# A change to a kernel

A Trainium2 kernel in Tile. Each change is traced through the code before it is run; then its result is given, and at the end why.

## The inputs

From the reference program:

~~~python
kernel_name = 'mk_xattn_ffn_d2_seqx_r4_7c2863'
~~~

The reference program's inputs, by name, type and shape:

~~~text
x: float32 [8, 256, 256]
ctx_768: float32 [8, 256, 192]
mask_BxS2_bf1: bool [8, 256]
L0_xattn_Wq: float32 [256, 256]
L0_xattn_Wk: float32 [192, 256]
L0_xattn_Wv: float32 [192, 256]
L0_xattn_Wo: float32 [256, 256]
L0_ffn_norm_gamma: float32 [256]
L0_ffn_slot_norm_gamma: float32 [256]
L0_ffn_slot_embeds: float32 [8, 128, 256]
L0_ffn_w1: float32 [8, 256, 1024]
L0_ffn_b1: float32 [8, 1024]
L0_ffn_w2: float32 [8, 1024, 256]
L0_ffn_b2: float32 [8, 256]
L1_xattn_w_q: float32 [256, 1024]
L1_xattn_w_k: float32 [192, 1024]
L1_xattn_w_v: float32 [192, 1024]
L1_xattn_w_out: float32 [1024, 256]
L1_xattn_b_out: float32 [256]
L1_ffn_W_r: float32 [256, 256]
L1_ffn_W_k: float32 [256, 256]
L1_ffn_W_v: float32 [256, 256]
L1_ffn_mu_r: float32 [256]
L1_ffn_mu_k: float32 [256]
~~~

## The kernel

This version passes the check below. Parts that the changes do not touch are left out, as marked.

~~~python
from contextlib import ExitStack
import concourse.bass as bass
import concourse.tile as tile
from concourse import mybir
from concourse.masks import make_identity
from concourse._compat import with_exitstack
F32 = mybir.dt.float32
U8 = mybir.dt.uint8
AF = mybir.ActivationFunctionType
ALU = mybir.AluOpType
AX = mybir.AxisListType
P = 128
B, S, D, C = 8, 256, 256, 192
NT = B * S // P
H = 16
HD0, HD1 = 16, 64
DA = H * HD1
E, SL, HID = 8, 128, 1024
BIG = float(2.0**100)
EPS = 1e-5
def run_grouped(steps, background, pieces, order, size=2):
    background = list(background)
    groups = [steps[i : i + size] for i in range(0, len(steps), size)]
    depth = max(len(s) for s in steps)
    for n in range(len(groups) + depth - 1):
        for k in order:
            if k is None:
                for piece in background[:pieces]:
                    piece()
                background = background[pieces:]
            elif 0 <= n - k < len(groups):
                for step in groups[n - k]:
                    if k < len(step) and step[k] is not None:
                        step[k]()
    for piece in background:
        piece()
def run_pipeline(steps, background=(), per_tick=1):
    background = list(background)
    depth = max(len(s) for s in steps)
    for n in range(len(steps) + depth - 1):
        for k in range(depth):
            i = n - k
            if 0 <= i < len(steps) and k < len(steps[i]) and steps[i][k] is not None:
                steps[i][k]()
        for _ in range(per_tick):
            if background:
                background.pop(0)()
    for piece in background:
        piece()
@with_exitstack
def kernel_body(ctx: ExitStack, tc: tile.TileContext, a: dict, out: bass.AP):
    nc = tc.nc
# ... lines 53 to 59 stand in the diff
        tc.keep_in_program_order(nc.tensor.transpose(out, in_, ident))
# ... lines 61 to 71 stand in the diff
    ident = const.tile([P, P], F32, name="ident")
    gam = const.tile([P, 2], F32, name="gam")
    sgam = const.tile([P, 2], F32, name="sgam")
    b1 = const.tile([P, E, HID // P], F32, name="b1")
    anyk = const.tile([P, B], F32, name="anyk")
    epsb = const.tile([P, 1], F32, name="epsb")
    make_identity(nc, ident)
    nc.gpsimd.memset(epsb, EPS)
    def load_x(p):
        nc.sync.dma_start(
            x_sb[:, 4 * p : 4 * p + 4, :],
            a["x"][512 * p : 512 * (p + 1), :].rearrange("(t p) d -> p t d", p=P),
        )
    def ln_half(half, name):
        mv = stat.tile([P, 8, 2], F32, tag="mv", name=f"mv_{name}")
        for i in range(8):
            st = stat.tile([P, 6], F32, tag="bst", bufs=4, name=f"bst_{name}_{i}")
            nc.vector.bn_stats(st, x_sb[:, half * 8 + i, :])
            nc.vector.bn_aggr(mv[:, i, :], st)
        rstd = stat.tile([P, 8], F32, tag="rstd", name=f"rstd_{name}")
        nc.scalar.activation(rstd, mv[:, :, 1], AF.Sqrt, bias=epsb)
        nc.vector.reciprocal(rstd, rstd)
        return mv, rstd
    def ln_pair(p, name):
        mv = stat.tile([P, 4, 2], F32, tag="mvp", bufs=4, name=f"mvp_{name}")
        for i in range(4):
            st = stat.tile([P, 6], F32, tag="bst", bufs=4, name=f"bst_{name}_{i}")
            nc.vector.bn_stats(st, x_sb[:, 4 * p + i, :])
            nc.vector.bn_aggr(mv[:, i, :], st)
        rstd = stat.tile([P, 4], F32, tag="rstdp", bufs=4, name=f"rstdp_{name}")
        nc.scalar.activation(rstd, mv[:, :, 1], AF.Sqrt, bias=epsb)
        nc.vector.reciprocal(rstd, rstd)
        return mv, rstd
    def normed(b, mv, scl, name, of=8):
        xh = work.tile([P, 2, D], F32, tag="xh", bufs=3, name=f"xh_{name}_{b}")
        for t in range(2):
            i = (2 * b + t) % of
            nc.vector.tensor_scalar(
                xh[:, t, :],
                x_sb[:, 2 * b + t, :],
                mv[:, i, 0:1],
                scl[:, i : i + 1],
                ALU.subtract,
                ALU.mult,
            )
        return xh
    def transposed(xh, name, turn=None):
        pt = ps_mm(f"pt_{name}")
        for c in range(2):
            for t in range(2):
                (turn or free_transpose)(
                    pt[:, c * 256 + t * P : c * 256 + (t + 1) * P],
                    xh[:, t, c * P : (c + 1) * P])
        return pt.rearrange("p (c n) -> p c n", c=2)
    moe_stats = {}
    moe_pool = ExitStack()
    snT = moe_pool.enter_context(tc.tile_pool(name="snp", bufs=1)).tile(
        [P, 2, E * SL], F32, name="snT"
    )
# ... lines 131 to 142 stand in the diff
        maskb = w0.tile([P, B * S], U8, name="maskb")
        nc.scalar.dma_start(maskb, a["mask"].partition_broadcast(P))
        wq = w0.tile([P, 2, 512], F32, name="wq")
        nc.scalar.dma_start(wq, a["wq0"].rearrange("(c p) f -> p c f", p=P))
        cq = w0.tile([P, 1], F32, name="cq")
        nc.scalar.dma_start(cq, a["cq"])
# ... lines 149 to 166 stand in the diff
        nc.vector.tensor_reduce(
            anyk, maskb.rearrange("p (b k) -> p b k", b=B), AX.X, ALU.max
        )
        ssq = stat.tile([P, E], F32, tag="ssq", bufs=1, name="ssq")
        def slot_sum(e):
            sq = work.tile([P, 2, D], F32, tag="xh", bufs=3, name=f"sq_{e}")
            nc.vector.tensor_tensor(sq[:, 0, :], se[:, e, :], se[:, e, :], ALU.mult)
            nc.vector.tensor_reduce(ssq[:, e : e + 1], sq[:, 0, :], AX.X, ALU.add)
        def slot_scale():
            nc.scalar.activation(ssq, ssq, AF.Sqrt)
            nc.vector.tensor_scalar(ssq, ssq, 1e-12, None, ALU.max)
            nc.vector.reciprocal(ssq, ssq)
            nc.vector.tensor_scalar(ssq, ssq, 16.0, None, ALU.mult)
        def slot_piece(e2):
            sn = work.tile([P, 2, D], F32, tag="xh", bufs=3, name=f"sn_{e2}")
            for t in range(2):
                e = 2 * e2 + t
                nc.vector.tensor_scalar(
                    sn[:, t, :], se[:, e, :], ssq[:, e : e + 1], None, ALU.mult
                )
            pt = transposed(sn, f"sn_{e2}", transpose)
            for c in range(2):
                nc.vector.tensor_scalar(
                    snT[:, c, e2 * 256 : (e2 + 1) * 256],
                    pt[:, c, :],
                    sgam[:, c : c + 1],
# ... lines 193 to 406 stand in the diff
        def routing(g):
            CT = pm.tile([P, 2, E, S], F32, tag="CT", bufs=2, name=f"CT_{g}")
            rzn = stat.tile([P, 4], F32, tag="rzn", bufs=2, name=f"rzn_{g}")
            slots = [
                pm.tile([P, 2, 2, SL], F32, tag="se", bufs=18, name=f"slots_{g}_{e}")
                for e in range(E)
            ]
            mv, rstd = moe_stats[g]
            scl = stat.tile([P, 4], F32, tag="scl", bufs=2, name=f"scl_{g}")
            def scales():
                nc.vector.tensor_tensor(scl, rstd, rstd, ALU.mult)
                nc.vector.tensor_tensor(scl, scl, mv[:, :, 1], ALU.mult)
                nc.scalar.activation(scl, scl, AF.Sqrt, scale=float(D))
                nc.vector.tensor_scalar(scl, scl, 1e-12, None, ALU.max)
                nc.vector.reciprocal(scl, scl)
                nc.vector.scalar_tensor_tensor(scl, scl, 16.0, rstd, ALU.mult, ALU.mult)
            steps = []
            for bl in range(2):
                b = 2 * g + bl
                st = {}
                def prepare(b=b, st=st):
                    st["xh"] = normed(b, mv, scl, "moe", of=4)
                    pt = transposed(st["xh"], f"xm_{b}")
                    xnT = pm.tile([P, 2, S], F32, tag="xnT", name=f"xnT_{b}")
                    for c in range(2):
                        nc.vector.tensor_scalar(
                            xnT[:, c, :], pt[:, c, :], gam[:, c : c + 1], None, ALU.mult
                        )
                    st["xnT"] = xnT
                def by_token(t, b=b, bl=bl, st=st):
                    pl = ps_big(f"ln_{b}_{t}")
                    for m in range(2):
                        for c in range(2):
                            nc.tensor.matmul(
                                pl[:, m * 512 : (m + 1) * 512],
                                lhsT=st["xnT"][:, c, t * P : (t + 1) * P],
# ... lines 443 to 446 left out
                    nm = stat.tile([P, 4], F32, tag="nm", bufs=4, name=f"nmn_{b}_{t}")
                    nc.vector.tensor_reduce(nm[:, 0:1], pl, AX.X, ALU.max, negate=True)
                    en = pm.tile([P, 1024], F32, tag="em", bufs=4, name=f"en_{b}_{t}")
                    z = stat.tile([P, 4], F32, tag="zm", bufs=4, name=f"zn_{b}_{t}")
                    nc.scalar.activation(
                        en, pl, AF.Exp, bias=nm[:, 0:1], accum_out=z[:, 0:1]
                    )
                    nc.vector.reciprocal(rzn[:, 2 * bl + t : 2 * bl + t + 1], z[:, 0:1])
                    st[f"en{t}"] = en
                    for m in range(2):
                        lg = pm.tile([P, 512], F32, tag="lg", bufs=6, name=f"lg_{b}_{t}_{m}")
                        nc.vector.tensor_copy(lg, pl[:, m * 512 : (m + 1) * 512])
                        st[f"lg{t}{m}"] = lg
                def turn_token(t, b=b, bl=bl, st=st):
                    for m in range(2):
                        pt = ps_mm(f"ptn_{b}_{t}_{m}")
                        for i in range(4):
                            e = 4 * m + i
                            nc.tensor.transpose(
                                pt[:, i * P : (i + 1) * P],
# ... lines 467 to 469 left out
                        nc.vector.tensor_copy(
                            CT[:, bl, 4 * m : 4 * m + 4, t * P : (t + 1) * P],
                            pt.rearrange("p (e n) -> p e n", e=4),
                        )
                def by_slot(q, b=b, st=st):
                    pl = ps_big(f"ls_{b}_{q}").rearrange("p (i n) -> p i n", i=4)
# ... lines 476 to 482 left out
                    nm = stat.tile([P, 4], F32, tag="nm", bufs=4, name=f"nms_{b}_{q}")
                    nc.vector.tensor_reduce(nm, pl, AX.X, ALU.max, negate=True)
                    es = pm.tile([P, 1024], F32, tag="em", bufs=4, name=f"es_{b}_{q}")
                    es = es.rearrange("p (i n) -> p i n", i=4)
                    z = stat.tile([P, 4], F32, tag="zm", bufs=4, name=f"zs_{b}_{q}")
                    for i in range(4):
                        nc.scalar.activation(
                            es[:, i, :],
                            pl[:, i, :],
                            AF.Exp,
                            bias=nm[:, i : i + 1],
                            accum_out=z[:, i : i + 1],
                        )
                    nc.vector.reciprocal(z, z)
                    nc.gpsimd.tensor_tensor(
                        es, es, z.unsqueeze(2).to_broadcast([P, 4, S]), ALU.mult
                    )
                    st[f"es{q}"] = es
                def turn_slot(q, b=b, st=st):
                    dt = pm.tile([P, 2, 512], F32, tag="dt", bufs=2, name=f"dt_{b}_{q}")
                    for t in range(2):
                        pt = ps_mm(f"pts_{b}_{q}_{t}")
                        for i in range(4):
                            nc.tensor.transpose(
                                pt[:, i * P : (i + 1) * P],
# ... lines 508 to 510 left out
                        nc.vector.tensor_copy(dt[:, t, :], pt)
                    st[f"dt{q}"] = dt
                def fill(q, b=b, bl=bl, st=st):
                    for c in range(2):
                        pf = ps_mm(f"pf_{b}_{q}_{c}")
# ... lines 516 to 523 left out
                        for i in range(4):
                            nc.vector.tensor_scalar(
                                slots[4 * q + i][:, c, bl, :],
# ... lines 527 to 529 left out
                                ALU.mult,
                            )
                steps.append([prepare])
                for t in range(2):
                    steps.append([lambda f=by_token, t=t: f(t), lambda f=turn_token, t=t: f(t)])
                for q in range(2):
                    steps.append(
# ... lines 537 to 542 left out
            pieces = [scales]
            depth = max(len(s) for s in steps)
            for n in range(len(steps) + depth - 1):
                for k in range(depth):
                    if 0 <= n - k < len(steps) and k < len(steps[n - k]):
                        pieces.append(steps[n - k][k])
            return pieces, slots, CT, rzn
        late = []
        def experts(g, slots):
            eos, cur = [], {}
            def up(e, hc):
                if hc == 0:
                    w1 = pm.tile([P, 2, HID], F32, tag="w1", name=f"w1_{g}_{e}")
                    nc.sync.dma_start(w1, a["w1"][e].rearrange("(c p) f -> p c f", p=P))
                    w2 = pm.tile([P, HID // P, D], F32, tag="w2", name=f"w2_{g}_{e}")
                    nc.sync.dma_start(w2, a["w2"][e].rearrange("(c p) f -> p c f", p=P))
                    b2 = pm.tile([P, D], F32, tag="b2", name=f"b2_{g}_{e}")
# ... lines 560 to 562 left out
                if hc % 2 == 0:
                    c_["ph"] = ps_mm(f"ph_{g}_{e}_{hc}").rearrange("p (i n) -> p i n", i=2)
# ... lines 565 to 573 left out
                ht = pm.tile([P, 256], F32, tag="ht", bufs=14, name=f"ht_{g}_{e}_{hc}")
                nc.scalar.activation(ht, ph, AF.Gelu, bias=b1[:, e, hc : hc + 1])
                c_["ht"].append(ht)
            def down(e, k):
                c_, b = cur[e], k // 4
                if k == 0:
                    c_["pe"] = ps_o(f"pe_{g}_{e}").rearrange("p (b d) -> p b d", b=2)
# ... lines 581 to 588 left out
                if k == 7:
                    eo = pm.tile([P, 2, D], F32, tag="se", bufs=18, name=f"eo_{g}_{e}")
                    nc.vector.tensor_tensor(
                        eo, c_["pe"], c_["b2"].unsqueeze(1).to_broadcast([P, 2, D]), ALU.add
                    )
                    eos.append(eo)
            def piece(e, hc):
                up(e, hc)
                if late:
                    late.pop(0)()
                if hc == HID // P - 1:
                    late.extend(lambda k=k: down(e, k) for k in range(8))
            return [lambda e=e, hc=hc: piece(e, hc) for e in range(E) for hc in range(8)], eos
        def combine(g, bl, t, eos, CT, rzn):
            pc = ps_mm(f"pc_{g}_{bl}_{t}")
            for e in range(E):
                nc.tensor.matmul(
                    pc[:, :D],
# ... lines 607 to 620 left out
        def finish(g, eos, CT, rzn):
            pieces = [
                lambda bl=bl, t=t: combine(g, bl, t, eos, CT, rzn)
# ... lines 624 to 629 left out
        pieces, slots, CT, rzn = routing(0)
        for piece in pieces:
            piece()
        ending = []
        for g in range(4):
# ... lines 635 to 637 left out
            if g < 3:
                moe_stats[g + 1] = ln_pair(g + 1, f"moe_{g + 1}")
                pieces, slots, CT, rzn = routing(g + 1)
# ... lines 641 to 648 left out
        for piece in late + ending:
# ... lines 650 to 652 left out
    with ExitStack() as l1:
        w1p = l1.enter_context(tc.tile_pool(name="w1p", bufs=1))
        p1 = l1.enter_context(tc.tile_pool(name="p1", bufs=2))
        wq = w1p.tile([P, 2, DA], F32, name="wq1")
        nc.sync.dma_start(wq, a["wq1"].rearrange("(c p) f -> p c f", p=P))
        wk = w1p.tile([P, 2, DA], F32, name="wk1")
        nc.sync.dma_start(wk[:, 0, :], a["wk1"][0:P, :])
        nc.sync.dma_start(wk[0:64, 1, :], a["wk1"][P:C, :])
        wv = w1p.tile([P, 2, DA], F32, name="wv1")
        nc.sync.dma_start(wv[:, 0, :], a["wv1"][0:P, :])
        nc.sync.dma_start(wv[0:64, 1, :], a["wv1"][P:C, :])
        wo = w1p.tile([P, DA // P, D], F32, name="wo1")
# ... lines 665 to 669 left out
        def proj1(b):
            QT = p1.tile([P, 8, S], F32, tag="QT", bufs=2, name=f"QT1_{b}")
            KT = p1.tile([P, 8, S], F32, tag="KT", bufs=2, name=f"KT1_{b}")
            V = p1.tile([P, 2, DA], F32, tag="V", bufs=2, name=f"V1_{b}")
            xT = p1.tile([P, 2, S], F32, tag="xT", bufs=1, name=f"xT1_{b}")
            tok = slice(S * b, S * (b + 1))
            def xt_piece():
                mv, rstd = xat_stats[b // 2]
                pt = transposed(normed(b, mv, rstd, "l1", of=4), f"x1_{b}", transpose)
                nc.vector.tensor_copy(xT, pt)
                for t in range(2):
                    nc.gpsimd.tensor_tensor(
                        x_sb[:, 2 * b + t, :], x_sb[:, 2 * b + t, :], bo, ALU.add
                    )
            def q_piece(t2):
                pq = ps_mm(f"q1_{b}_{t2}").rearrange("p (t n) -> p t n", t=2)
                for i in range(2):
                    t = 2 * t2 + i
                    for c in range(2):
                        matmul(
                            pq[:, i, :],
                            lhsT=wq[:, c, t * P : (t + 1) * P],
                            rhs=xT[:, c, :],
                            start=(c == 0),
                            stop=(c == 1),
                        )
                nc.vector.tensor_scalar(
                    QT[:, 2 * t2 : 2 * t2 + 2, :], pq, HD1**-0.5, None, ALU.mult
                )
            def k_piece(t2):
                pk = ps_mm(f"k1_{b}_{t2}").rearrange("p (t n) -> p t n", t=2)
                for i in range(2):
                    t = 2 * t2 + i
                    matmul(
                        pk[:, i, :],
                        lhsT=wk[:, 0, t * P : (t + 1) * P],
                        rhs=ctx0T[:, tok],
                        start=True,
                        stop=False,
                    )
                    matmul(
                        pk[:, i, :],
                        lhsT=wk[0:65, 1, t * P : (t + 1) * P],
                        rhs=ctx1T[0:65, tok],
                        start=False,
                        stop=True,
                    )
                nc.scalar.copy(KT[:, 2 * t2 : 2 * t2 + 2, :], pk)
            def v_piece(u, m):
                pv = ps_mm(f"v1_{b}_{u}_{m}")
                t0 = S * b + u * P
                cols = slice(m * 512, (m + 1) * 512)
                matmul(
                    pv, lhsT=ctx0T[:, t0 : t0 + P], rhs=wv[:, 0, cols], start=True, stop=False
                )
                matmul(
                    pv, lhsT=ctx1T[0:65, t0 : t0 + P], rhs=wv[0:65, 1, cols], start=False, stop=True
                )
                if m == 0:
                    nc.scalar.copy(V[:, u, cols], pv)
                else:
                    nc.vector.tensor_copy(V[:, u, cols], pv)
            pieces = [xt_piece]
# ... lines 733 to 736 left out
        def steps1(b, QT, KT, V):
            steps = []
            blk = {}
            for t in range(8):
                tag = f"1_{b}_{t}"
                st = {}
                def scores(t=t, tag=tag, st=st):
                    sc = ps_big(f"sc_{tag}").rearrange("p (h q k) -> p h q k", h=2, q=2)
# ... lines 745 to 754 left out
                    nm = stat.tile([P, 2, 2], F32, tag="nm1", bufs=4, name=f"nm_{tag}")
                    nc.vector.tensor_reduce(nm, sc, AX.X, ALU.max, negate=True)
                    ex = p1.tile([P, 2, 2, S], F32, tag="ex", bufs=4, name=f"ex_{tag}")
                    z = stat.tile([P, 2, 2], F32, tag="z1", bufs=4, name=f"z_{tag}")
                    for qb in range(2):
                        for i in range(2):
                            nc.scalar.activation(
# ... lines 762 to 764 left out
                                bias=nm[:, i, qb : qb + 1],
                                accum_out=z[:, i, qb : qb + 1],
                            )
                    st["ex"], st["z"] = ex, z
                def norm(tag=tag, st=st):
                    rz = stat.tile([P, 2, 2], F32, tag="rz1", bufs=4, name=f"rz_{tag}")
                    nc.vector.reciprocal(rz, st["z"])
                    ex = st["ex"].rearrange("p h q k -> p (h q) k")
# ... lines 773 to 778 left out
                def transposes(tag=tag, st=st):
                    et = p1.tile([P, 2, 2, S], F32, tag="et", bufs=4, name=f"et_{tag}")
                    for i in range(2):
                        pt = ps_mm(f"pe_{tag}_{i}").rearrange("p (c q) -> p c q", c=2)
                        for qb in range(2):
                            for c in range(2):
                                transpose(
                                    pt[:, c, qb * P : (qb + 1) * P],
                                    st["ex"][:, i, qb, c * P : (c + 1) * P])
                        nc.vector.tensor_copy(et[:, i, :, :], pt)
                    st["et"] = et
                def values(t=t, tag=tag, st=st):
                    if t == 0:
                        blk["ot"] = p1.tile([P, 8, S], F32, tag="ot", bufs=2, name=f"ot_{tag}")
                    if t % 2 == 0:
                        blk["o"] = ps_o(f"o_{tag}").rearrange("p (t q) -> p t q", t=2)
                    for c in range(2):
                        for i in range(2):
                            h = 2 * t + i
                            matmul(
                                blk["o"][64 * i : 64 * i + 64, t % 2, :],
                                lhsT=V[:, c, h * HD1 : (h + 1) * HD1],
                                rhs=st["et"][:, i, c, :],
                                start=(c == 0),
                                stop=(c == 1),
                            )
                    if t % 2 == 1:
                        nc.scalar.copy(blk["ot"][:, t - 1 : t + 1, :], blk["o"])
                def project(tag=tag):
                    po = ps_mm(f"po_{tag}").rearrange("p (q d) -> p q d", q=2)
                    for qb in range(2):
                        for c in range(8):
                            matmul(
                                po[:, qb, :],
                                lhsT=blk["ot"][:, c, qb * P : (qb + 1) * P],
                                rhs=wo[:, c, :],
                                start=(c == 0),
                                stop=(c == 7),
                            )
                    nc.vector.tensor_tensor(
                        x_sb[:, 2 * b : 2 * b + 2, :], po, x_sb[:, 2 * b : 2 * b + 2, :], ALU.add
                    )
# ... lines 821 to 827 left out
        ops, pieces = proj1(0)
        for piece in pieces:
            piece()
        steps, background = [], []
        for b in range(B):
            steps += steps1(b, *ops)
            if b < B - 1:
                ops, pieces = proj1(b + 1)
# ... lines 836 to 838 left out
        background = [f or (lambda: None) for f in background]
        background.insert(80, half1)
        run_grouped(steps, background, 4, (0, 3, None, 1, 2))
    with ExitStack() as l1f:
# ... lines 843 to 854 left out
        steps = []
        for b in range(B):
            st = {}
            def mix(b=b, st=st):
                mv, rstd = ffn_stats[b // 4]
                pt = transposed(normed(b, mv, rstd, "ffn"), f"xf_{b}")
# ... lines 861 to 879 left out
            def keys(b=b, st=st):
                pk = ps_mm(f"pk_{b}")
# ... lines 882 to 907 left out
            def values(b=b, st=st):
                pv = ps_mm(f"pv_{b}")
                for t in range(2):
                    for d in range(2):
                        nc.tensor.matmul(
                            pv[:, t * D : (t + 1) * D],
                            lhsT=st["ka"][:, d, t * P : (t + 1) * P],
                            rhs=wts["wvT"][:, d, :],
                            start=(d == 0),
                            stop=(d == 1),
                        )
                y = pf_.tile([P, 2, D], F32, tag="y", name=f"y_{b}")
                yf = y.rearrange("p t d -> p (t d)")
                nc.vector.tensor_tensor(yf, pv, st["rs"], ALU.mult)
                nc.gpsimd.tensor_tensor(
                    yf, yf, x_sb[:, 2 * b : 2 * b + 2, :].rearrange("p t d -> p (t d)"), ALU.add
                )
                nc.sync.dma_start(
                    out[S * b : S * (b + 1), :].rearrange("(t p) d -> p t d", p=P), y
                )
            steps.append([mix, keys, values])
        run_pipeline(steps)
def _layout(i):
    import numpy as np
    f = lambda k: np.asarray(i[k])
    cols = lambda v: np.ascontiguousarray(v.reshape(2, P).T)
# ... lines 934 to 938 left out
    cq = np.zeros((P, 1), np.float32)
# ... lines 940 to 983 left out
~~~

## The check

Each version is built for the chip and then run in the instruction-level simulator with its race detector on. The run must end, and the outputs must be finite and agree with the reference within bounds. A version can fail by a data race, a semaphore race, a deadlock, NaN or inf, wrong values, a read of memory that it has not written, or a refusal by the build. The simulator fills memory that was never written with NaN and refuses most reads of bytes that still belong to an earlier tile. Tile gives a tile its slot at its first write; tiles of one tag take their slots in the order in which the code first writes them, while other ready work may be reordered; a deadlock over slots is found when the kernel is built.

## Change 1, to the kernel above

~~~diff
--- before.py
+++ after.py
@@ -53,7 +53,7 @@
     const = ctx.enter_context(tc.tile_pool(name="const", bufs=1))
     stat = ctx.enter_context(tc.tile_pool(name="stat", bufs=2))
     work = ctx.enter_context(tc.tile_pool(name="work", bufs=2))
-    ps = ctx.enter_context(tc.tile_pool(name="ps", bufs=1, space=bass.MemoryType.PSUM))
+    psum = {}
     def matmul(out, lhsT, rhs, start, stop):
         tc.keep_in_program_order(nc.tensor.matmul(out, lhsT=lhsT, rhs=rhs, start=start, stop=stop))
     def transpose(out, in_):
@@ -61,11 +61,11 @@
     def free_transpose(out, in_):
         nc.tensor.transpose(out, in_, ident)
     def ps_big(name):
-        return ps.tile([P, 1024], F32, tag="big", bufs=2, name=name)
+        return psum["pool"].tile([P, 1024], F32, tag="big", bufs=2, name=name)
     def ps_mm(name):
-        return ps.tile([P, 512], F32, tag="mm", bufs=3, name=name)
+        return psum["pool"].tile([P, 512], F32, tag="mm", bufs=3, name=name)
     def ps_o(name):
-        return ps.tile([P, 512], F32, tag="o", bufs=1, name=name)
+        return psum["pool"].tile([P, 512], F32, tag="o", bufs=1, name=name)
     x_sb = const.tile([P, NT, D], F32, name="x_sb")
     ctx0T = const.tile([P, B * S], F32, name="ctx0T")
     ctx1T = const.tile([P, B * S], F32, name="ctx1T")
@@ -131,12 +131,17 @@
     with ExitStack() as l0:
         w0 = l0.enter_context(tc.tile_pool(name="w0", bufs=1))
         p0 = l0.enter_context(tc.tile_pool(name="p0", bufs=2))
+        psum["pool"] = l0.enter_context(
+            tc.tile_pool(name="ps0", bufs=1, space=bass.MemoryType.PSUM)
+        )
         def load_ctx(p):
             cols = slice(512 * p, 512 * (p + 1))
             nc.sync.dma_start(ctx0T[:, cols], a["ctxT"][0:P, cols])
             nc.sync.dma_start(ctx1T[0:64, cols], a["ctxT"][P:C, cols])
         wk = w0.tile([P, 2, 512], F32, name="wk")
         nc.scalar.dma_start(wk[:, 0, :], a["wk0"][0:P, :])
+        nc.vector.memset(wk[64:66, 1, :], 0.0)
+        nc.vector.memset(wk[64:66, 1, HD0 + 1 : 512 : 32], 1.0)
         nc.scalar.dma_start(wk[0:65, 1, :], a["wk0"][P : C + 1, :])
         load_ctx(0)
         load_x(0)
@@ -149,18 +154,24 @@
         wv = w0.tile([P, 2, D], F32, name="wv")
         nc.sync.dma_start(wv[:, 0, :], a["wv0"][0:P, :])
         nc.sync.dma_start(wv[0:64, 1, :], a["wv0"][P:C, :])
-        nc.gpsimd.memset(wv[64:65, 1, :], 0.0)
+        nc.gpsimd.memset(wv[64:66, 1, :], 0.0)
         for p in range(1, 4):
             load_x(p)
         for p in range(1, 4):
             load_ctx(p)
-        wo = w0.tile([P, 2, D], F32, name="wo")
-        nc.sync.dma_start(wo, a["wo0"].rearrange("(c p) f -> p c f", p=P))
+        wo = w0.tile([P, 4, D], F32, name="wo")
+        nc.gpsimd.memset(wo, 0.0)
+        for j in range(4):
+            nc.sync.dma_start(
+                wo[32 * j : 32 * j + HD0, :, :],
+                a["wo0"].rearrange("(t j d) f -> j d t f", t=4, j=4)[j],
+            )
         se = w0.tile([P, E, D], F32, name="se")
         nc.sync.dma_start(se, a["slots"].rearrange("e s d -> s e d"))
         nc.sync.dma_start(gam, a["gamma"])
         nc.sync.dma_start(sgam, a["sgamma"])
         nc.sync.dma_start(b1, a["b1"])
+        nc.vector.memset(ctx1T[64:66, :], 1.0)
         nc.vector.tensor_scalar(
             ctx1T[64:65, :], maskb[64:65, :], -1.0, BIG, ALU.add, ALU.mult
         )
@@ -193,214 +204,212 @@
                     None,
                     ALU.mult,
                 )
-        Vs = [w0.tile([P, 4, H // 2, 3, HD0], F32, name=f"V0_{i}") for i in range(2)]
+        Vs = [w0.tile([P, 2, H, 32], F32, name=f"V0_{i}") for i in range(3)]
         for v in Vs:
-            nc.gpsimd.memset(v[:, :, :, 1, :], 0.0)
-        def proj0(p):
-            QT = p0.tile([P, 4, 512], F32, tag="QT", name=f"QT0_{p}")
-            KT = p0.tile([P, 4, 512], F32, tag="KT", name=f"KT0_{p}")
-            V = Vs[p % 2]
-            xT = p0.tile([P, 2, 512], F32, tag="xT", name=f"xT0_{p}")
-            tok = slice(512 * p, 512 * (p + 1))
-            def xt_piece(bl):
-                b = 2 * p + bl
+            nc.gpsimd.memset(v[:, :, :, HD0:32], 0.0)
+            nc.gpsimd.memset(v[:, :, :, HD0 : HD0 + 1], 1.0)
+        NMs = [w0.tile([P, 2, 4, P], F32, name=f"NM0_{i}") for i in range(2)]
+        for m in NMs:
+            nc.gpsimd.memset(m, 0.0)
+        def proj0(b):
+            to = {}
+            tok = slice(S * b, S * (b + 1))
+            def begin():
+                to["QT"] = p0.tile([P, 4, S], F32, tag="QT", bufs=3, name=f"QT0_{b}")
+                to["KT"] = p0.tile([P, 4, S], F32, tag="KT", bufs=3, name=f"KT0_{b}")
+                to["V"] = Vs[b % 3]
+                to["xT"] = p0.tile([P, 2, S], F32, tag="xT", bufs=2, name=f"xT0_{b}")
+            def xt_piece():
                 mv, rstd = stats0[b // 2]
                 pt = transposed(normed(b, mv, rstd, "l0", of=4), f"x0_{b}", transpose)
-                nc.vector.tensor_copy(xT[:, :, bl * S : (bl + 1) * S], pt)
-            def q_piece(t):
-                pq = ps_mm(f"q0_{p}_{t}")
-                for c in range(2):
+                nc.vector.tensor_copy(to["xT"], pt)
+            def q_piece(t2):
+                pq = ps_mm(f"q0_{b}_{t2}").rearrange("p (t n) -> p t n", t=2)
+                for i in range(2):
+                    t = 2 * t2 + i
+                    for c in range(2):
+                        matmul(
+                            pq[:, i, :],
+                            lhsT=wq[:, c, t * P : (t + 1) * P],
+                            rhs=to["xT"][:, c, :],
+                            start=(c == 0),
+                            stop=(c == 1),
+                        )
+                nc.vector.tensor_scalar(
+                    to["QT"][:, 2 * t2 : 2 * t2 + 2, :], pq, HD0**-0.5, cq, ALU.mult, ALU.add
+                )
+            def k_piece(t2):
+                pk = ps_mm(f"k0_{b}_{t2}").rearrange("p (t n) -> p t n", t=2)
+                for i in range(2):
+                    t = 2 * t2 + i
                     matmul(
-                        pq,
-                        lhsT=wq[:, c, t * P : (t + 1) * P],
-                        rhs=xT[:, c, :],
-                        start=(c == 0),
-                        stop=(c == 1),
-                    )
-                nc.vector.tensor_scalar(
-                    QT[:, t, :], pq, HD0**-0.5, cq, ALU.mult, ALU.add
-                )
-            def k_piece(t):
-                pk = ps_mm(f"k0_{p}_{t}")
-                matmul(
-                    pk, lhsT=wk[:, 0, t * P : (t + 1) * P], rhs=ctx0T[:, tok], start=True, stop=False
-                )
-                matmul(
-                    pk,
-                    lhsT=wk[0:65, 1, t * P : (t + 1) * P],
-                    rhs=ctx1T[0:65, tok],
-                    start=False,
-                    stop=True,
-                )
-                for bl in range(2):
-                    cols = slice(bl * S, (bl + 1) * S)
-                    nc.vector.tensor_scalar(
-                        KT[:, t, cols],
-                        pk[:, cols],
-                        anyk[:, 2 * p + bl : 2 * p + bl + 1],
-                        None,
-                        ALU.mult,
-                    )
-            def v_piece(u):
-                pv = ps_mm(f"v0_{p}_{u}")
+                        pk[:, i, :],
+                        lhsT=wk[:, 0, t * P : (t + 1) * P],
+                        rhs=ctx0T[:, tok],
+                        start=True,
+                        stop=False,
+                    )
+                    matmul(
+                        pk[:, i, :],
+                        lhsT=wk[0:66, 1, t * P : (t + 1) * P],
+                        rhs=ctx1T[0:66, tok],
+                        start=False,
+                        stop=True,
+                    )
+                nc.scalar.activation(
+                    to["KT"][:, 2 * t2 : 2 * t2 + 2, :], pk, AF.Copy, scale=anyk[:, b : b + 1]
+                )
+            def v_piece():
+                pv = ps_mm(f"v0_{b}")
                 for w in range(2):
-                    t0 = 512 * p + (2 * u + w) * P
+                    t0 = S * b + w * P
                     o = pv[:, w * D : (w + 1) * D]
                     matmul(
                         o, lhsT=ctx0T[:, t0 : t0 + P], rhs=wv[:, 0, :], start=True, stop=False
                     )
                     matmul(
-                        o, lhsT=ctx1T[0:65, t0 : t0 + P], rhs=wv[0:65, 1, :], start=False, stop=True
+                        o, lhsT=ctx1T[0:66, t0 : t0 + P], rhs=wv[0:66, 1, :], start=False, stop=True
                     )
                 for w in range(2):
                     nc.scalar.copy(
-                        V[:, 2 * u + w, :, 0:3:2, :],
-                        pv[:, w * D : (w + 1) * D].rearrange(
-                            "p (i e d) -> p i e d", i=H // 2, e=2
-                        ),
-                    )
-            pieces = [lambda bl=bl: xt_piece(bl) for bl in range(2)]
-            pieces += [lambda t=t: q_piece(t) for t in range(4)]
-            pieces += [lambda t=t: k_piece(t) for t in range(4)]
-            pieces += [lambda u=u: v_piece(u) for u in range(2)]
-            return (QT, KT, V), pieces
-        def steps0(p, QT, KT, V):
-            steps = []
-            for bl in range(2):
-                b = 2 * p + bl
-                blk = {}
-                for n in range(8):
-                    t, u = n // 2, n % 2
-                    heads = (4 * t + u, 4 * t + u + 2)
-                    tag = f"0_{b}_{n}"
-                    st = {}
-                    def scores(n=n, t=t, u=u, heads=heads, tag=tag, st=st, blk=blk, b=b, bl=bl):
-                        if n == 0:
-                            blk["Z"] = stat.tile([P, 2, H], F32, tag="Z0", bufs=2, name=f"Z_{tag}")
-                        sc = ps_big(f"sc_{tag}").rearrange("p (h q k) -> p h q k", h=2, q=2)
-                        for qb in range(2):
-                            for i in range(2):
-                                j = u + 2 * i
-                                r = slice(32 * j, 32 * j + HD0 + 1)
-                                q0 = bl * S + qb * P
-                                matmul(
-                                    sc[:, i, qb, :],
-                                    lhsT=QT[r, t, q0 : q0 + P],
-                                    rhs=KT[r, t, bl * S : (bl + 1) * S],
-                                    start=True,
-                                    stop=True,
-                                )
-                        nm = stat.tile([P, 2, 2], F32, tag="nm0", bufs=4, name=f"nm_{tag}")
-                        nc.vector.tensor_reduce(nm, sc, AX.X, ALU.max, negate=True)
-                        ex = p0.tile([P, 2, 2, S], F32, tag="ex", bufs=4, name=f"ex_{tag}")
-                        for qb in range(2):
-                            for i, h in enumerate(heads):
-                                nc.scalar.activation(
-                                    ex[:, i, qb, :],
-                                    sc[:, i, qb, :],
-                                    AF.Exp,
-                                    bias=nm[:, i, qb : qb + 1],
-                                    accum_out=blk["Z"][:, qb, h : h + 1],
-                                )
-                        st["ex"] = ex
-                    def transposes(tag=tag, st=st):
-                        et = p0.tile([P, 2, 2, S], F32, tag="et", bufs=4, name=f"et_{tag}")
-                        for i in range(2):
-                            pt = ps_mm(f"pe_{tag}_{i}").rearrange("p (c q) -> p c q", c=2)
-                            for qb in range(2):
-                                for c in range(2):
-                                    transpose(
-                                        pt[:, c, qb * P : (qb + 1) * P],
-                                        st["ex"][:, i, qb, c * P : (c + 1) * P])
-                            nc.vector.tensor_copy(et[:, i, :, :], pt)
-                        st["et"] = et
-                    def values(n=n, t=t, u=u, tag=tag, st=st, blk=blk, bl=bl):
-                        if n == 0:
-                            blk["o"] = ps_o(f"o_{tag}")
-                        for c in range(2):
-                            for i in range(2):
-                                pair = 2 * t + i
-                                g, half = pair % 4, pair // 4
-                                v = V[:, 2 * bl + c, pair, u : u + 2, :]
-                                matmul(
-                                    blk["o"][32 * g : 32 * g + 32, half * S : (half + 1) * S],
-                                    lhsT=v.rearrange("p e d -> p (e d)"),
-                                    rhs=st["et"][:, i, c, :],
-                                    start=(u == 0 and c == 0),
-                                    stop=(u == 1 and c == 1),
-                                )
-                    def weights(tag=tag, blk=blk):
-                        rz = stat.tile([P, 2, H], F32, tag="rz0", bufs=2, name=f"rz_{tag}")
-                        nc.vector.reciprocal(rz, blk["Z"])
-                        rb = p0.tile([P, 2, D], F32, tag="rb", bufs=1, name=f"rb_{tag}")
-                        nc.gpsimd.tensor_copy(
-                            rb.rearrange("p q (h d) -> p q h d", h=H),
-                            rz.unsqueeze(3).to_broadcast([P, 2, H, HD0]),
-                        )
-                        pz = ps_mm(f"pz_{tag}").rearrange("p (c q) -> p c q", c=2)
-                        for half in range(2):
-                            for qb in range(2):
-                                transpose(
-                                    pz[:, half, qb * P : (qb + 1) * P],
-                                    rb[:, qb, half * P : (half + 1) * P])
-                        zb = p0.tile([P, 2, S], F32, tag="zb", bufs=1, name=f"zb_{tag}")
-                        nc.scalar.copy(zb, pz)
-                        blk["zb"] = zb
-                    def scale(tag=tag, blk=blk):
-                        ot = p0.tile([P, 2, S], F32, tag="ot", bufs=2, name=f"ot_{tag}")
-                        nc.vector.tensor_tensor(
-                            ot, blk["o"].rearrange("p (c q) -> p c q", c=2), blk["zb"], ALU.mult
-                        )
-                        blk["ot"] = ot
-                    def project(tag=tag, blk=blk, b=b):
-                        po = ps_mm(f"po_{tag}").rearrange("p (q d) -> p q d", q=2)
-                        for qb in range(2):
-                            for half in range(2):
-                                matmul(
-                                    po[:, qb, :],
-                                    lhsT=blk["ot"][:, half, qb * P : (qb + 1) * P],
-                                    rhs=wo[:, half, :],
-                                    start=(half == 0),
-                                    stop=(half == 1),
-                                )
-                        nc.vector.tensor_tensor(
-                            x_sb[:, 2 * b : 2 * b + 2, :],
-                            po,
-                            x_sb[:, 2 * b : 2 * b + 2, :],
-                            ALU.add,
-                        )
-                    if n < 7:
-                        steps.append([scores, transposes, values])
-                    else:
-                        def last_transposes(transposes=transposes, weights=weights):
-                            transposes()
-                            weights()
-                        def last_values(values=values, scale=scale):
-                            values()
-                            scale()
-                        steps.append([scores, last_transposes, last_values, project])
-            return steps
+                        to["V"][:, w, :, 0:HD0],
+                        pv[:, w * D : (w + 1) * D].rearrange("p (h d) -> p h d", h=H),
+                    )
+            pieces = [xt_piece]
+            pieces += [lambda t=t: k_piece(t) for t in range(2)]
+            pieces += [v_piece]
+            pieces += [lambda t=t: q_piece(t) for t in range(2)]
+            return to, begin, pieces
+        def scores(q, k):
+            sc = psum["pool"].tile(
+                [P, 4, 2, S], F32, tag="sc", bufs=1, name="sc_" + "_".join(map(str, q or k))
+            )
+            if k:
+                b, t, kc = k
+                to = tos[b]
+                for j in range(4):
+                    r = slice(32 * j, 32 * j + HD0 + 2)
+                    matmul(
+                        sc[:, j, 1, :],
+                        lhsT=to["KT"][r, t, kc * P : (kc + 1) * P],
+                        rhs=to["QT"][r, t, :],
+                        start=True,
+                        stop=True,
+                    )
+            if q:
+                b, t, qb = q
+                for j in range(4):
+                    r = slice(32 * j, 32 * j + HD0 + 1)
+                    matmul(
+                        sc[:, j, 0, :],
+                        lhsT=tos[b]["QT"][r, t, qb * P : (qb + 1) * P],
+                        rhs=tos[b]["KT"][r, t, :],
+                        start=True,
+                        stop=True,
+                    )
+            if k:
+                ex = p0.tile([P, 4, S], F32, tag="ex", bufs=7, name="ex_" + "_".join(map(str, k)))
+                nc.scalar.activation(ex, sc[:, :, 1, :], AF.Exp)
+                to[f"ex{k[1]}{k[2]}"] = ex
+            if q:
+                nc.vector.tensor_reduce(
+                    NMs[(2 * b + t // 2) % 2][:, qb, t, HD0 + 1 : P : 32],
+                    sc[:, :, 0, :],
+                    AX.X,
+                    ALU.max,
+                    negate=True,
+                )
+        def pair_maxima(b, t2, to):
+            pt = ps_mm(f"nm_{b}_{t2}").rearrange("p (t q) -> p t q", t=2)
+            nm = NMs[(2 * b + t2) % 2]
+            for i in range(2):
+                for qb in range(2):
+                    transpose(pt[:, i, qb * P : (qb + 1) * P], nm[:, qb, 2 * t2 + i, :])
+            qt = to["QT"][:, 2 * t2 : 2 * t2 + 2, :]
+            nc.vector.tensor_tensor(qt, pt, qt, ALU.add)
+        def values(b, t2, to):
+            po = ps_o(f"o_{b}_{t2}").rearrange("p (t q) -> p t q", t=2)
+            for i in range(2):
+                t = 2 * t2 + i
+                for kc in range(2):
+                    for j in range(4):
+                        matmul(
+                            po[32 * j : 32 * j + 32, i, :],
+                            lhsT=to["V"][:, kc, 4 * t + j, :],
+                            rhs=to[f"ex{t}{kc}"][:, j, :],
+                            start=(kc == 0),
+                            stop=(kc == 1),
+                        )
+            if t2 == 0:
+                to["ot"] = p0.tile([P, 4, S], F32, tag="ot", bufs=2, name=f"ot_{b}")
+            zs = p0.tile([P, 2, S], F32, tag="zs", bufs=2, name=f"zs_{b}_{t2}")
+            nc.vector.stream_shuffle(zs, po, [HD0] * 32)
+            ot = to["ot"][:, 2 * t2 : 2 * t2 + 2, :]
+            nc.scalar.copy(ot, po)
+            nc.gpsimd.tensor_tensor(ot, ot, zs, ALU.divide)
+        def project(b, qb, to):
+            if qb == 0:
+                to["po"] = ps_mm(f"po_{b}").rearrange("p (q d) -> p q d", q=2)
+            for t in range(4):
+                matmul(
+                    to["po"][:, qb, :],
+                    lhsT=to["ot"][:, t, qb * P : (qb + 1) * P],
+                    rhs=wo[:, t, :],
+                    start=(t == 0),
+                    stop=(t == 3),
+                )
+            if qb == 1:
+                nc.vector.tensor_tensor(
+                    x_sb[:, 2 * b : 2 * b + 2, :],
+                    to["po"],
+                    x_sb[:, 2 * b : 2 * b + 2, :],
+                    ALU.add,
+                )
+        whole = {}
+        def at(h, f):
+            whole.setdefault(h, []).append(f)
         stats0 = [ln_pair(0, "l0_0")]
-        ops, pieces = proj0(0)
-        for piece in pieces[6:10] + pieces[10:] + pieces[:6]:
-            piece()
+        tos = []
+        for b in range(B):
+            to, begin, pieces = proj0(b)
+            tos.append(to)
+            if b == 0:
+                begin()
+                for k in (1, 2, 3, 0, 4, 5):
+                    pieces[k]()
+            else:
+                at(8 * b - 8, begin)
+                for k in range(6):
+                    at(8 * b - 7 + k, pieces[k])
         stats0 += [ln_pair(p, f"l0_{p}") for p in range(1, 4)]
-        steps, background = [], []
-        for p in range(4):
-            steps += steps0(p, *ops)
-            if p < 3:
-                ops, pieces = proj0(p + 1)
-                background += pieces + [None] * (16 - len(pieces))
-            else:
-                background += [lambda e2=e2: slot_piece(e2) for e2 in range(4)]
-        for e in range(E):
-            background[12 + 16 * (e // 4) + e % 4] = lambda e=e: slot_sum(e)
-        def half0():
+        def finish_slots():
             moe_stats[0] = ln_pair(0, "moe_0")
             slot_scale()
-        background = [f or (lambda: None) for f in background]
-        background.insert(45, half0)
-        run_grouped(steps, background, 2, (0, 3, None, 1, 2))
+        for e in range(E):
+            at(9 + e, lambda e=e: slot_sum(e))
+        at(34, finish_slots)
+        for e2 in range(4):
+            at(58 + e2, lambda e2=e2: slot_piece(e2))
+        for b in range(B):
+            for qb in range(2):
+                at(8 * b + 15 + qb, lambda b=b, qb=qb: project(b, qb, tos[b]))
+        for h in range(8 * B + 9):
+            q, k = [
+                (i // 8, i % 8 // 2, i % 2) if 0 <= i < 8 * B else None for i in (h, h - 6)
+            ]
+            if q or k:
+                scores(q, k)
+            k = h - 4
+            if k % 4 == 0 and 0 <= k < 8 * B:
+                pair_maxima(k // 8, k % 8 // 4, tos[k // 8])
+            for f in whole.get(h, ()):
+                f()
+            k = h - 9
+            if k % 4 == 0 and 0 <= k < 8 * B:
+                values(k // 8, k % 8 // 4, tos[k // 8])
+    psum["pool"] = ctx.enter_context(
+        tc.tile_pool(name="ps", bufs=1, space=bass.MemoryType.PSUM)
+    )
     xat_stats = {}
     with ExitStack() as l0f:
         pm = l0f.enter_context(tc.tile_pool(name="pm", bufs=2))
~~~

### Trace

1. The hunks in order.
 - H1: the shared PSUM pool `ps` becomes `psum["pool"]`; `ps_big`, `ps_mm`, `ps_o` look it up.
 - H2: pool `ps0` opens inside `l0`; `wk[64:66, 1, :]` gets 0.0, with 1.0 at columns 17, 49, ..., 497, before the DMA of rows 0 to 64.
 - H3: `wv` rows 64 and 65 are zeroed; `wo` becomes [P, 4, D], zeroed, with four DMAs of 16 rows; `ctx1T[64:66]` gets 1.0.
 - H4: three `Vs` of [P,2,H,32], two `NMs`, `proj0` per batch, `scores`, `pair_maxima`, `values`, `project`, and a schedule over h = 0..72; afterwards pool `ps` opens in `ctx`.

2. PSUM space. `sc` is [P, 4, 2, 256] F32: 8192 bytes, 4 banks, `bufs=1`. `mm` takes 3 and `o` takes 1, so 8 of 8. The `l0` body never calls `ps_big`. After `l0` closes, `ps` takes big 2 x 2, mm 3, o 1, again 8. No PSUM tile is requested before `ps0` exists. `moe_pool` (SBUF) is entered before `ps`, and the line closing it is left out; whether closing order across the two memories matters cannot be read from the code.

3. SBUF growth. Old `p0`: QT 16, KT 16, xT 8, ex 16, et 16, rb 2, zb 2, ot 4 = 80 KiB. New: QT 12, KT 12, xT 4, ex 28, ot 8, zs 4 = 68. In `w0`, Vs stays 12, NMs adds 8, wo adds 2. The sum falls by 2 KiB.

4. The extra K row. Is row 65 defined on both operands? `nc.vector.memset(wk[64:66, 1, :], 0.0)` and the strided 1.0 write it; the DMA to `wk[0:65, 1, :]` replaces row 64 only, with an overlap Tile orders. `ctx1T[64:66, :]` becomes 1.0, then the mask `tensor_scalar` rewrites row 64. Thus `wk[0:66]` x `ctx1T[0:66]` adds 1 at feature 32j+17. The `wk0`, `wq0` and `cq` padding at that feature is in left-out layout lines. Row 65 of `wv` is 0, so V is unaffected. All these engine writes start at partition 64. The later layer still reads `ctx1T[0:65]`, whose row 64 is unchanged in value.

5. KT scaling: `AF.Copy, scale=anyk[:, b : b + 1]` reads PSUM and writes SBUF on ScalarE; the Trainium skill's ScalarE page allows scale as a per-partition pointer. A fully masked batch gives K = 0, score 0 and maximum 0; exp gives 1, and Z = 256, so the divisor is nonzero.

6. `scores`, first trips. At h = 0, q = (0,0,0), k = None: four 17-row matmuls write `sc[:, j, 0, :]`, one bank per j. Then VectorE reduces to [P,4], and the destination `HD0 + 1 : P : 32` is columns 17, 49, 81, 113: four. At h = 6, k = (0,0,0): 18-row matmuls write `sc[:, j, 1, :]`, then q = (0,3,0) writes the other halves. The variable `b` is reassigned by q, but `to` stays that of k, so `to[f"ex{k[1]}{k[2]}"]` stores correctly. At h = 64, q = None and the reduce is skipped.

7. Bank hazards in `sc`. Do different row tiles share a bank? Row tile j writes only bank j (512 fp32 for both halves), so no. Does the second `start` lose the first half? It clears bits, not data, and neither half accumulates. ScalarE's Exp and VectorE's reduce read the same banks; Tile orders same-bank access by two engines. Half 0 or 1 may be unwritten at the ends, but each reader is guarded by `if k` or `if q`.

8. `pair_maxima` at h = 4m+4 handles q items 4m to 4m+3, all emitted by h = 4m+3. The first k item 4m comes at h = 4m+6. NM parity is t2: at h = 4 it reads `NMs[0]` while q writes `NMs[1]`; t = 0 of batch 1 writes `NMs[0]` at h = 8. The rest of NM is zero by memset, so adding the transpose to QT changes only rows 32j+17. The add has one PSUM input and one SBUF input. The k-matmul then yields score + mask - max, with KT row 17 = anyk. A separate q-pass reads 17 rows, so it never meets that row.

9. `values` at h = 4m+9 reads ex items 4m to 4m+3; item 4m+3 is made by `scores` at the same h, earlier in the body. Last: k = 60 at h = 69, ex 63 at h = 69. Output `po[32 * j : 32 * j + 32, i, :]` uses column tile j; kc = 0 starts and kc = 1 adds, and i = 0 is complete before i = 1 clears the bank bits. The four j differ in quadrant, so one group's clear does not reach another's.

10. Normalisation. V column 16 is 1 and 17 to 31 are 0, set over the zeroed region, and `nc.scalar.copy` touches only 0:16. So row 32j+16 of `po` is Z. `stream_shuffle(zs, po, [HD0] * 32)` broadcasts row 16 within each 32-partition quadrant. The VectorE page lists STREAM_SHUFFLE with PSUM operands at 1x. ScalarE copies `po` to `ot`; GpSimd divides two SBUF tensors, never PSUM. Rows 17 to 31 are 0/Z = 0 and row 16 is 1; both meet zero rows of `wo`. Whether GpSimd takes `ALU.divide` the Trainium skill does not say.

11. Head order. QT and KT block t, strip j is head 4t+j; `V[:, kc, 4 * t + j, :]` is the same head; `"(t j d) f -> j d t f"` puts rows 16(4t+j)+d at strip j, block t. The old pair arithmetic, 2(2t+i)+u with j = u+2i, also gives 4t+j in natural order. Each DMA moves [16,4,256] into [16,4,256]. The `wo` memset precedes those DMAs and covers the gaps.

12. Lifetimes. Batch b's pieces run at 8b-7 to 8b-2 and its first q is at 8b. V slot b%3 is rewritten at 8b-4; batch b-3's last read is at 8b-11. QT and KT are first written at 8b-3 and 8b-6, after batch b-3's last k at 8b-11. For ex, item i reuses item i-7: with i-7 = 4m, values ran at 4m+9 and the new write is at 4m+13. `ot` of b-2 is finished by 8b, and the new one starts at 8b+9. No slot waits on later program-ordered PE work.

13. `project(b, 0)` at 8b+15 and `project(b, 1)` at 8b+16 hold one `mm` slot. Between them come `scores` and one `nm` tile, which has another of the three slots. Both `ot` halves end at 8b+13. For b = 7 these are h = 71 and 72, the last trips of range(73).

14. Slot and statistics work. `slot_sum` at 9 to 16, scale at 34, pieces at 58 to 61. `ln_pair(0, "moe_0")` at 34 needs batches 0 and 1, whose residual was added by h = 24. Its `mvp` slot was `l0_0`'s, last read at h = 1.

15. Names. At h = 64 the tile name is `sc_7_1_0`, already used by q at h = 58, and `sc_1_0_0` recurs in the next layer. Slots go by tag, each tile object is held separately, and the code shows no uniqueness check; this remains a doubt, not a fault.

16. Weighing. No access is unordered, unwritten or misplaced in the printed lines. The riskiest new access is the Exp without a bias, resting on QT row 32j+17; `nc.vector.tensor_tensor(qt, pt, qt, ALU.add)`, two trips before the first k, closes it. Residual doubts are build matters: repeated names, GpSimd divide, pool closing order. The forecast is a pass.

Verdict before the run: it passes the check (chance of passing: 77 in 100).

### Result

The version was refused by the build.

~~~text
AssertionError: tensor_tensor on nc.gpsimd: divide with in0 dt.float32, in1 dt.float32 and out dt.float32 has no Pool-engine datapath: with a floating-point out the Pool engine runs only pow, or add, subtract and mult on floating-point inputs (neuron-cc: NCC_IBIR766 "the Pool engine only supports pow/add/subtract/mult for float TensorTensor", or NCC_IXCG966 / NCC_IXCG083 when in0 is a 32- or 64-bit integer); use nc.vector.tensor_tensor
  line 990, in kernel: kernel_body(tc, aps, out)
  line 409, in kernel_body: values(k // 8, k % 8 // 4, tos[k // 8])
  line 349, in values: nc.gpsimd.tensor_tensor(ot, ot, zs, ALU.divide)
~~~

## Trying a fix

The build refuses `nc.gpsimd.tensor_tensor(ot, ot, zs, ALU.divide)`, line 349 in `values`, called from line 409. All three operands are float32, and the message says that with a floating-point output the Pool engine runs only pow, or add, subtract and mult. The first call comes at h = 9, where k = 0. Steps 10 and 16 left GpSimd divide as a doubt; the change introduced it with the new normalisation. The repair has to divide by the broadcast sum with supported operations. The message offers `nc.vector.tensor_tensor`; a VectorE `reciprocal` of `zs` followed by a GpSimd `mult` serves, uses two forms the kernel already runs, and leaves the tensor-tensor step on GpSimd. The other printed GpSimd `tensor_tensor` calls use add or mult.

~~~diff
--- before.py
+++ after.py
@@ -347,5 +347,6 @@
             ot = to["ot"][:, 2 * t2 : 2 * t2 + 2, :]
             nc.scalar.copy(ot, po)
-            nc.gpsimd.tensor_tensor(ot, ot, zs, ALU.divide)
+            nc.vector.reciprocal(zs, zs)
+            nc.gpsimd.tensor_tensor(ot, ot, zs, ALU.mult)
         def project(b, qb, to):
             if qb == 0:
~~~

Both new lines use accepted forms on float32 SBUF tiles. Row 16 of each quadrant holds a positive sum, so the reciprocal is finite; rows 17 to 31 stay zero and row 16 becomes about 1, against zero rows of `wo`. No tile or byte is added, and `zs` passes from shuffle to reciprocal to multiply in order. Repeated tile names, pool closing order and a slot deadlock were not reached by the build, so they remain as risks; a pass is likelier. Chance of passing: 77 in 100.

The patched version passed the check.

The run confirms that the reciprocal and the Pool mult pass both the build and the simulator's comparison; the repeated names, the pool closing order and the slots raised no refusal either. The patched version was not run on a chip. For the check the patch cures the fault: the sum still divides, as a reciprocal and a product. It gives up doing the whole division on Pool, since VectorE takes an extra instruction. The printed code shows no other Pool divide.

## Why change 1 failed

The deciding rule comes from the message: the operations that Pool accepts in a floating-point `tensor_tensor` form a short list, and divide is outside it. The refusal depends on engine, operation and dtype, so no data, slot or order could avert it. Before the change the normalisation met no such refusal because layer 0 formed its reciprocal on VectorE, `nc.vector.reciprocal(rz, blk["Z"])`, and applied it with `nc.vector.tensor_tensor` and `ALU.mult`; in that normalisation Pool only copied.

On a chip. The build refuses this version, so no program exists and nothing reaches a chip.

The trace in hindsight. Step 10 went wrong. It reached the deciding line, established that both operands are in SBUF, and left open "Whether GpSimd takes `ALU.divide`". Step 16 then counted this among the residual doubts and still forecast a pass. Operand memory was tested; the pair of engine and ALU operation was not.

The printed code gave a warning. The earlier version's printed Pool `tensor_tensor` calls use `ALU.mult` or `ALU.add` only. The change introduced the only printed Pool divide, so an operation new to that engine deserved to lead the ranking. The other two doubts of step 16, repeated names and pool closing order, did not stop the patched version.

To carry over. When a change gives a Pool `tensor_tensor` with a floating-point output an ALU operation that no earlier Pool call uses, check the operation against what that engine runs (by this message pow, or add, subtract and mult on floating-point inputs), apart from whether its operands are in SBUF.
